# A change to a kernel

A Trainium2 kernel in raw Bass. Each change is traced through the code before it is run; then its result is given, and at the end why.

## The inputs

From the reference program:

~~~python
kernel_name = 'mk_seq_preln_d2_jaxref_r8_31c526'
~~~

The reference program's inputs, by name, type and shape:

~~~text
L0_attn_x: float32 [2, 1024, 128]
L0_attn_Wq: float32 [128, 128]
L0_attn_bq: float32 [128]
L0_attn_Wk: float32 [128, 128]
L0_attn_bk: float32 [128]
L0_attn_Wv: float32 [128, 128]
L0_attn_bv: float32 [128]
L0_attn_Wo: float32 [128, 128]
L0_attn_bo: float32 [128]
L0_ffn_w_gate: float32 [352, 128]
L0_ffn_w_up: float32 [352, 128]
L0_ffn_w_down: float32 [128, 352]
L1_attn_log_A: float32 [128, 32]
L1_attn_B_w: float32 [32, 128]
L1_attn_B_b: float32 [32]
L1_attn_C_w: float32 [32, 128]
L1_attn_C_b: float32 [32]
L1_attn_D_skip: float32 [128]
L1_attn_dt_w: float32 [128, 128]
L1_attn_dt_b: float32 [128]
L1_ffn_gate_w: float32 [128, 8]
L1_ffn_w1: float32 [8, 128, 512]
L1_ffn_b1: float32 [8, 512]
L1_ffn_w2: float32 [8, 512, 128]
L1_ffn_b2: float32 [8, 128]
~~~

## The kernel

This version passes the check below. Parts that the changes do not touch are left out, as marked.

~~~python
from contextlib import ExitStack
import numpy as np
import concourse.bass as bass
from concourse import mybir
F32 = mybir.dt.float32
BF16 = mybir.dt.bfloat16
F32R = mybir.dt.float32r
I32 = mybir.dt.int32
ALU = mybir.AluOpType
ACT = mybir.ActivationFunctionType
AX = mybir.AxisListType
P = 128
BATCH = 2
SEQ = 1024
TOKENS = BATCH * SEQ
D = 128
TILES = TOKENS // P
BANK = 512
# ... lines 19 to 23 left out
PASSES = BATCH * HEADS // QUAD
QC = QUAD * HD
KT = SEQ // P
# ... lines 27 to 29 left out
ATT_SCALE = 1.0 / float(np.sqrt(np.float32(HD)))
VW = 16
STEPS = 2 * KT
MAX_TILES = 2
PASS_TILES = QUAD * KT
# ... lines 35 to 42 left out
RING = 4
QB = 16
NSTATE = 32
ROUNDS = NSTATE // RING
# ... lines 47 to 53 left out
def build_kernel(nc, i, out):
    ctx = ExitStack()
    def sb(name, shape, dt=F32):
        return ctx.enter_context(nc.sbuf_tensor(name, shape, dt))
    def sem(name):
        return ctx.enter_context(nc.semaphore(name))
    with ctx:
        ps = ctx.enter_context(nc.psum_tensor("ps", [P, 8, BANK], F32))
        x = sb("x", [P, TILES, D])
        xc = sb("xc", [P, TILES, D])
        sq = sb("sq", [P, TILES, D])
        xt = sb("xt", [P, TOKENS])
# ... lines 66 to 71 stand in the diff
        wgu_t = sb("wgu_t", [P, 2, FFN])
        wd_t = sb("wd_t", [P, 3, D])
        wdt = sb("wdt", [P, D])
        wbc = sb("wbc", [P, 2, D])
        cols = sb("cols", [P, 4])
        log_a = sb("log_a", [P, NSTATE])
        sel = sb("sel", [P, NSTATE])
        sel_b = sb("sel_b", [P, NSTATE], BF16)
        wgate = sb("wgate", [P, EXPERTS])
        b1r = sb("b1r", [EXPERTS * HT, P])
        b2 = sb("b2", [EXPERTS, D])
# ... lines 83 to 87 left out
        def sb(name, shape, dt=F32):
            return phase.enter_context(nc.sbuf_tensor(name, shape, dt))
        w4 = sb("w4", [P, 4, D])
        perm = sb("perm", [P, 2, P])
        cos = sb("cos", [P, SEQ])
        sin = sb("sin", [P, SEQ])
# ... lines 94 to 101 left out
        vq = [sb(f"vq{n}", [P, KT, QUAD, VW]) for n in range(SETS)]
        v = sb("v", [P, PASSES, KT, QC])
# ... lines 104 to 113 left out
        den = sb("den", [P, BATCH, HEADS * SEQ // P])
        rden = sq[:].rearrange("p (b t) c -> p b (t c)", b=BATCH)
# ... lines 116 to 125 left out
        cbr = sb("cbr", [P, RING, SEQ])
        abar = sb("abar", [P, RING, SEQ])
        hst = sb("hst", [P, RING, SEQ])
        hc = sb("hc", [P, RING, SEQ])
        dtx = sb("dtx", [P, TOKENS])
        ln_u = sb("ln_u", [P, SEQ])
        a_neg = sb("a_neg", [P, NSTATE])
        dt = sb("dt", [P, TOKENS])
        zt = sb("zt", [P, TOKENS])
        bc32 = sb("bc32", [P, 2, TOKENS])
        bcp = sb("bcp", [P, TOKENS], BF16)
        dtb = sb("dtb", [P, 2, KT, D])
        dtxt = sb("dtxt", [P, BATCH, KT, D])
        bt = sb("bt", [P, BATCH, KT, NSTATE])
# ... lines 140 to 162 left out
        o_dram = nc.dram_tensor("o_dram", (PASSES, P, SEQ), F32, kind="Internal").ap()
        c_dram = nc.dram_tensor("c_dram", (EXPERTS, TOKENS), F32, kind="Internal").ap()
        s_dram = nc.dram_tensor("s_dram", (BATCH, NSTATE, SEQ), F32, kind="Internal").ap()
        r_dram = nc.dram_tensor("r_dram", (BATCH, HEADS, SEQ), F32, kind="Internal").ap()
# ... lines 167 to 171 left out
        s_rstd = sem("s_rstd")
# ... lines 173 to 209 left out
        s_res = sem("s_res")
# ... lines 211 to 222 left out
        s_skip = sem("s_skip")
# ... lines 224 to 233 left out
        s_dt = sem("s_dt")
# ... lines 235 to 238 left out
        s_bc = sem("s_bc")
        s_a = sem("s_a")
        s_abar = sem("s_abar")
        s_bb = sem("s_bb")
        s_dxt_ps = sem("s_dxt_ps")
        s_dxt = sem("s_dxt")
        s_dtb = sem("s_dtb")
        s_tdb = sem("s_tdb")
        s_c_out = [sem(f"s_c_out{n}") for n in range(BATCH)]
        s_c = [sem(f"s_c{n}") for n in range(RING)]
        s_dbx = sem("s_dbx")
# ... lines 250 to 256 stand in the diff
        s_ediff = sem("s_ediff")
        s_comb = sem("s_comb")
        s_combt_ps = sem("s_combt_ps")
        s_combt = sem("s_combt")
        s_b2 = sem("s_b2")
        s_l1 = sem("s_l1")
        s_gelu = sem("s_gelu")
        s_l2 = sem("s_l2")
        s_moe = sem("s_moe")
        s_acc = sem("s_acc")
        s_mstep = sem("s_mstep")
# ... lines 268 to 282 left out
            ins.then_inc(s_v1, 1)
            nc.vector.wait_ge(s_v1, count["dve"])
        def pool_step(ins):
            count["pool"] += 1
            ins.then_inc(s_p1, 1)
            nc.gpsimd.wait_ge(s_p1, count["pool"])
        def bc(ap2, n):
            return ap2.unsqueeze(2).to_broadcast([ap2.shape[0], ap2.shape[1], n])
        def inflow_ps(m):
            return ps[:, 2 * (m % 2):2 * (m % 2) + 2, :]
        def turned(m):
# ... lines 294 to 300 stand in the diff
            dve_step(nc.vector.tensor_reduce(stat[:, 0, a:b], x[:, a:b, :], AX.X, ALU.add))
            dve_step(nc.vector.tensor_scalar(stat[:, 1, a:b], stat[:, 0, a:b], 1.0 / D, None, ALU.mult))
            if k % 2:
                nc.vector.wait_ge(s_turned, 4 * k)
            nc.vector.tensor_tensor(xc[:, a:b, :], x[:, a:b, :], bc(stat[:, 1, a:b], D),
                                    ALU.subtract).then_inc(s_centred, 1)
        def norm_dve_var(k, h):
            a, b = h * TILES // 2, (h + 1) * TILES // 2
            nc.vector.wait_ge(s_squared, 2 * k + h + 1)
            nc.vector.tensor_reduce(stat[:, 2, a:b], sq[:, a:b, :], AX.X, ALU.add).then_inc(s_var, 1)
        def norm_dve_scale(k, h):
            a, b = h * TILES // 2, (h + 1) * TILES // 2
            u = 2 * k + h
            nc.vector.wait_ge(s_rstd, u + 1)
            nc.vector.wait_ge(s_centred, u + 1)
            nc.vector.tensor_tensor(xc[:, a:b, :], xc[:, a:b, :], bc(stat[:, 3, a:b], D),
                                    ALU.mult).then_inc(s_normed, 1)
        def norm_dve_b(k, h):
            norm_dve_var(k, h)
            norm_dve_scale(k, h)
# ... lines 321 to 329 left out
        def norm_pool(k, h):
            a, b = h * TILES // 2, (h + 1) * TILES // 2
            u = 2 * k + h
            nc.gpsimd.wait_ge(s_var, u + 1)
            if k:
                nc.gpsimd.wait_ge(s_normed, u - 1)
            pool_step(nc.gpsimd.tensor_scalar(stat[:, 3, a:b], stat[:, 2, a:b], 1.0 / D, EPS, ALU.mult, ALU.add))
            nc.gpsimd.tensor_tensor(stat[:, 3, a:b], stat[:, 3, a:b], expo[:, a:b], ALU.pow).then_inc(s_rstd, 1)
        def turn_pe(k, g, bank=None):
# ... lines 339 to 342 left out
            for j in range(4):
                mm = nc.tensor.transpose(ps[:, bank, j * P:(j + 1) * P], xc[:, 4 * g + j, :], ident[:])
            mm.then_inc(s_turned, 1)
        def turn_act(k, g, bank=None):
# ... lines 347 to 350 left out
            if k == 3:
                nc.scalar.wait_ge(s_skip, BATCH)
            nc.scalar.activation(xt[:, g * BANK:(g + 1) * BANK], ps[:, bank, :], ACT.Copy).then_inc(s_xt, 1)
# ... lines 354 to 357 left out
        def x_half(t, h):
            return t[:, 8 * h:8 * h + 8, :].rearrange("p t c -> p (t c)")
        def quant(n, src, dst, ready, free=None, scaled=None, before_last=None, reduced=None):
# ... lines 361 to 367 left out
            dve_step(nc.vector.tensor_scalar(blk[:, 1], blk[:, 0], 1.0 / 6.0, 1e-12, ALU.mult, ALU.max))
# ... lines 369 to 371 left out
            dve_step(nc.vector.scalar_tensor_tensor(blocks(q), blocks(src), BELOW, bc(blk[:, 2], QB), ALU.mult, ALU.mult))
# ... lines 373 to 376 left out
            dve_step(nc.vector.tensor_scalar(e, e, 1.5, 2.0 ** 22, ALU.max, ALU.mult))
            dve_step(nc.vector.tensor_tensor(q, q, e, ALU.add))
# ... lines 379 to 383 left out
            nc.vector.tensor_tensor(blocks(dst), blocks(q), bc(blk[:, 1], QB), ALU.mult).then_inc(s_quant, 1)
# ... lines 385 to 389 left out
        def _(sp):
# ... lines 391 to 393 left out
            sp.dma_start(ident[:], i["ident"]).then_inc(s_const, 16)
# ... lines 395 to 401 left out
            for b, t in (("bv", bv_all), ("bo", bo_all)):
                sp.dma_start(t[:], i["L0_attn_" + b].rearrange("(o c) -> o c", o=1).to_broadcast([P, D])).then_inc(s_const, 16)
# ... lines 404 to 416 left out
            sp.dma_start(cols[:, 0:1], col("dt_b")).then_inc(s_w34, 16)
            sp.dma_start(cols[:, 3:4], col("D_skip")).then_inc(s_w34, 16)
            for n in range(4):
                rows = slice(NSTATE * n, NSTATE * (n + 1))
                for m, w in enumerate("BC"):
                    sp.dma_start(wbc[rows, m], i[f"L1_attn_{w}_w"]).then_inc(s_w34, 16)
                    sp.dma_start(cols[rows, 1 + m:2 + m], col(w + "_b")).then_inc(s_w34, 16)
# ... lines 424 to 436 left out
            def load_heads(it, p, f):
                for h in range(QUAD):
                    q, k = (t[bass.ds(it, 1), f].rearrange("o n (d h) t -> (o n d) h t", h=QUAD)[0:2 * HD, h]
                            for t in (q_dram, k_dram))
                    sp.dma_start(km[p][32 * h:32 * h + 32, f], k.unsqueeze(0).to_broadcast([2, 2 * HD, BANK])).then_inc(s_qm[p], 16)
                    for a in range(2):
                        sp.dma_start(qm[p][32 * h + 16 * a:32 * h + 16 * a + 16, f],
                                     q[HD * a:HD * a + HD].unsqueeze(0).to_broadcast([2, HD, BANK])).then_inc(s_qm[p], 16)
            def load(it, p):
                for f in range(2):
                    sp.dma_start(qs[p][0:PROD, f], q_dram[bass.ds(it, 1), f].rearrange(
                        "o n (d h) t -> (o n d) (h t)", h=QUAD).unsqueeze(1).to_broadcast([PARTS * HD, PARTS, QUAD * BANK])).then_inc(s_qk[p], 16)
# ... lines 449 to 492 left out
            def load_out(b):
# ... lines 494 to 497 left out
                sp.dma_start(num[:, b * SEQ:(b + 1) * SEQ], rows[:, 0:HD]).then_inc(s_num, 16)
            def load_denominators(b):
# ... lines 500 to 502 left out
                sp.dma_start(rden[:, b], r_dram[b].unsqueeze(1).to_broadcast([HEADS, HD, SEQ])).then_inc(s_num, 16)
# ... lines 504 to 514 left out
            def load_gate(e, p):
                sp.dma_start(gate[:, p], c_dram[bass.ds(e, 1)].to_broadcast([P, TOKENS])).then_inc(s_gate[p], 16)
# ... lines 517 to 519 left out
            def load_c(b, n, slot):
                m = NSTATE * b + n
                if not (isinstance(m, int) and m < RING):
                    sp.wait_ge(s_hc, m - RING + 1)
                sp.dma_start(cbr[:, slot], s_dram[b, bass.ds(n, 1)].to_broadcast([P, SEQ])).then_inc(s_c[slot], 16)
            for b in range(BATCH):
                sp.wait_ge(s_bc, 4 * (b + 1))
                sp.dma_start(s_dram[b], bc32[0:NSTATE, 1, b * SEQ:(b + 1) * SEQ]).then_inc(s_c_out[b], 16)
                if b == 0:
                    sp.wait_ge(s_c_out[0], 16)
                    sp.wait_ge(s_quant, HID_PIECE[3] + 1)
                    for n in range(RING):
                        load_c(0, n, n)
            sp.wait_ge(s_c_out[1], 16)
            for b in range(BATCH):
                with sp.Fori(0 if b else 1, NSTATE // RING) as k:
                    for n in range(RING):
                        load_c(b, RING * k + n, n)
# ... lines 538 to 541 left out
            load_gate(1, 1)
            with sp.Fori(1, EXPERTS // 2) as r:
                for p in range(2):
                    sp.wait_ge(s_moe, 2 + CHUNKS * (2 * r + p - 1))
                    load_expert(2 * r + p, p)
                    load_gate(2 * r + p, p)
            ov = out.rearrange("b (t p) c -> p (b t) c", p=P)
            for c in range(CHUNKS):
                sp.wait_ge(s_final, c + 1)
                sp.dma_start(ov[:, 4 * c:4 * c + 4], x[:, 4 * c:4 * c + 4]).then_inc(s_out, 16)
            sp.wait_ge(s_out, 16 * CHUNKS)
# ... lines 553 to 558 stand in the diff
            for h in range(2):
                norm_pool(0, h)
            pool.wait_ge(s_rstd, 2)
            for n in range(SETS):
                ins = nc.gpsimd.memset(vq[n][:], 1.0)
            pool_step(ins)
            def third_part(u):
                b = u % 2
                pool.wait_ge(s_rest, u + 1)
                pool.wait_ge(s_part2, u + 1)
                nc.gpsimd.tensor_tensor(parts[:, u % CHUNKS, 2], rest[:, b], parts[:, u % CHUNKS, 1], ALU.subtract).then_inc(s_part3, 1)
# ... lines 570 to 591 left out
            norm_pool(1, 0)
            norm_pool(1, 1)
            norm_pool(2, 0)
            norm_pool(2, 1)
            def outflow(b, n, slot, turn):
                m = NSTATE * b + n
                pool.wait_ge(s_scan, m + 1)
                pool.wait_ge(s_c[slot], 16 * (NSTATE // RING * b + turn + 1))
                if not (isinstance(m, int) and m < RING):
                    pool.wait_ge(s_y3, m - RING + 1)
                nc.gpsimd.tensor_tensor(hc[:, slot], hst[:, slot], cbr[:, slot], ALU.mult).then_inc(s_hc, 1)
            def outflows(b, k):
                for n in range(RING):
                    outflow(b, RING * k + n, n, k)
            pool.wait_ge(s_normed, 6)
            for b in range(BATCH):
                pool.wait_ge(s_dt, 2 * (b + 1))
                if b == 0:
                    outflows(0, 0)
                with pool.Fori(0 if b else 1, ROUNDS) as k:
                    outflows(b, k)
            def split_weights(e, p):
                pool.wait_ge(s_w12[p], 16 * (e + 2 - p))
                nc.gpsimd.tensor_tensor(w12_h[:, p], w12[p], zero[:].unsqueeze(2).to_broadcast([P, 2, HIDDEN]),
                                        ALU.subtract).then_inc(s_w_h, 1)
# ... lines 617 to 623 stand in the diff
            norm_pool(3, 1)
            pool.wait_ge(s_rstd, 8)
            split_weights(1, 1)
            with pool.Fori(1, EXPERTS // 2) as k:
                for p in range(2):
                    split_weights(2 * k + p, p)
        @block.scalar
        def _(act):
            for h in range(2):
                norm_act(0, h)
            act.wait_ge(s_wt_ps, 1)
            nc.scalar.activation(wt[:, 0:4, :], ps[:, 4, :], ACT.Copy).then_inc(s_wt, 1)
            nc.scalar.activation(wt[:, 4:6, :], ps[:, 5, 0:2 * D], ACT.Copy).then_inc(s_wt, 1)
            nc.scalar.activation(bperm[:], ps[:, 5, 2 * D:2 * D + 4].rearrange("p (n k) -> p n k", k=2), ACT.Copy).then_inc(s_wt, 1)
            def second_part(u):
                act.wait_ge(s_rest, u + 1)
                nc.scalar.activation(parts[:, u % CHUNKS, 1], rest[:, u % 2], ACT.Copy).then_inc(s_part2, 1)
            turn_act(0, 0)
            turn_act(0, 1)
            for u in range(2 * CHUNKS):
# ... lines 644 to 647 left out
                nc.scalar.activation(parts[:, u % CHUNKS, 0], rot[:, b, 2], ACT.Copy).then_inc(s_part1, 1)
# ... lines 649 to 654 left out
            def one_pass(it, first, between={}):
                for s in range(STEPS):
                    if s in between:
                        between[s]()
                    for j in range(4):
# ... lines 660 to 663 left out
                        nc.scalar.activation(prob[:, n % 8], ps[:, 4 + (first + n) % 3], ACT.Exp,
                                             scale=ATT_SCALE).then_inc(s_exp, 1)
                    if s == KT:
                        evacuate(it, 0)
                evacuate(it, 1)
            def evacuate(it, half):
                act.wait_ge(s_pv, STEPS * it + KT * (half + 1))
                act.wait_ge(s_o_out[half], 16 * (it + 1))
                nc.scalar.activation(o_sb[:, half], ps[:, 7], ACT.Copy).then_inc(s_o, 1)
# ... lines 673 to 678 left out
            def turned_weights():
                act.wait_ge(s_wft_ps, 1)
                nc.scalar.activation(wgu_t[:], ps[:, 1:3, 0:FFN], ACT.Copy).then_inc(s_wft, 1)
                nc.scalar.activation(wd_t[:, 0:2], ps[:, 3, 0:2 * D].rearrange("p (t c) -> p t c", c=D), ACT.Copy).then_inc(s_wft, 1)
                nc.scalar.activation(wd_t[0:FFN - 2 * P, 2], ps[0:FFN - 2 * P, 3, 2 * D:3 * D], ACT.Copy).then_inc(s_wft, 1)
            def turned_x(g, bank):
                act.wait_ge(s_turned, 4 + g + 1)
                act.wait_ge(s_v_ps, 4)
                nc.scalar.activation(xt[:, g * BANK:(g + 1) * BANK], ps[:, bank, :], ACT.Copy).then_inc(s_xt, 1)
            def turned_hidden(g):
                for j in range(3):
# ... lines 690 to 693 left out
                    nc.scalar.activation(hid_t[0:rows, j], ps[0:rows, 4 + j], ACT.Copy).then_inc(s_ht, 1)
            def evacuated(p):
                g, m = divmod(p, 2)
                w = slice(m * 2 * FFN, (m + 1) * 2 * FFN)
# ... lines 698 to 703 left out
                nc.scalar.activation(gu[:, g % 2, 1, w].rearrange("p (t c) -> p t c", c=FFN), ps[:, 2:4, 0:FFN],
                                     ACT.Copy).then_inc(s_silu, 1)
# ... lines 706 to 717 left out
            def z_projected(c):
                w = slice(c * BANK, (c + 1) * BANK)
                act.wait_ge(s_zps, 3 * c + 1)
                nc.scalar.activation(zt[:, w], ps[:, Z_BANK[c]], ACT.Identity, bias=cols[:, 0:1]).then_inc(s_z, 1)
            def softplus_exp(b):
                w = slice(b * SEQ, (b + 1) * SEQ)
                act.wait_ge(s_z, 2 * (b + 1))
                nc.scalar.activation(dt[:, w], zt[:, w], ACT.Abs).then_inc(s_e, 1)
                act.wait_ge(s_e, 2 * b + 1)
                nc.scalar.activation(dt[:, w], dt[:, w], ACT.Exp, scale=-1.0).then_inc(s_e, 1)
            def first_parts(b):
                w = slice(b * SEQ, (b + 1) * SEQ)
                act.wait_ge(s_bc, 4 * (b + 1))
                nc.scalar.activation(bcp[:, w], bc32[:, 0, w], ACT.Copy).then_inc(s_bp, 1)
            def softplus_ln(b):
                w = slice(b * SEQ, (b + 1) * SEQ)
                act.wait_ge(s_u, b + 1)
                if b:
                    act.wait_ge(s_dt, 2 * b)
                nc.scalar.activation(ln_u[:], dtx[:, w], ACT.Ln).then_inc(s_ln, 1)
            def second_parts(b):
                w = slice(b * SEQ, (b + 1) * SEQ)
                act.wait_ge(s_rest3, b + 1)
                nc.scalar.activation(bcp[64:P, w], bc32[64:P, 0, w], ACT.Copy).then_inc(s_bp2, 1)
            def factors(m):
                b, n = divmod(m, NSTATE)
                if m >= RING:
                    act.wait_ge(s_scan, m - RING + 1)
                nc.scalar.activation(abar[:, m % RING], dt[:, b * SEQ:(b + 1) * SEQ], ACT.Exp,
                                     scale=a_neg[:, n:n + 1]).then_inc(s_abar, 1)
            def turned_dtx(b, half):
                act.wait_ge(s_dxt_ps, 3 * b + half + 1)
                nc.scalar.activation(dtxt[:, b, 4 * half:4 * half + 4].rearrange("p k c -> p (k c)"), ps[:, 4 + half],
                                     ACT.Copy).then_inc(s_dxt, 1)
            def turned_b(b):
# ... lines 753 to 758 stand in the diff
                act.wait_ge(s_dxt, 3 * (b + 1))
                if t >= 2:
                    act.wait_ge(s_tdb, t - 1)
                for k in range(KT):
                    ins = nc.scalar.activation(dtb[:, t % 2, k], dtxt[:, b, k], ACT.Copy, scale=bt[:, b, k, n:n + 1])
                    if k % 4 == 3:
                        ins.then_inc(s_dtb, 1)
            evacuated(4)
            norm_act(2, 0)
            for p in range(5, PAIRS):
                evacuated(p)
            act.wait_ge(s_dtw_ps, 1)
            nc.scalar.activation(ssm_t[:], ps[:, 0, 0:3 * D].rearrange("p (t c) -> p t c", c=D), ACT.Copy).then_inc(s_dtw, 1)
            nc.scalar.activation(b1t[:, 0:EXPERTS * HT], ps[:, 0, 3 * D:3 * D + EXPERTS * HT], ACT.Copy).then_inc(s_dtw, 1)
            nc.scalar.activation(sel_b[:], sel[:], ACT.Copy).then_inc(s_selb, 1)
            turn_act(2, 0)
            turn_act(2, 1)
            z_projected(0)
            z_projected(1)
            turned_hidden(2)
            nc.scalar.activation(a_neg[:], log_a[:], ACT.Exp).then_inc(s_a, 1)
            softplus_exp(0)
            first_parts(0)
            turned_hidden(3)
            softplus_ln(0)
            second_parts(0)
            act.wait_ge(s_a, 2)
            act.wait_ge(s_dt, 1)
# ... lines 787 to 792 stand in the diff
            factors(2)
            factors(3)
            scaled(3)
            turn_act(2, 2, 5)
            turn_act(2, 3, 6)
            scaled(4)
            z_projected(2)
            factors(4)
            z_projected(3)
            softplus_exp(1)
            for m in range(5, BATCH * NSTATE):
                if turned(m):
                    scaled(m)
                if m == NSTATE:
                    act.wait_ge(s_dt, 3)
                factors(m)
                if m == 6:
                    softplus_ln(1)
                if m == 10:
# ... lines 812 to 817 stand in the diff
                if m == 22:
                    turned_b(1)
            def turn_and_round(g):
                turn_act(3, g)
                nc.scalar.activation(xh[:, g * BANK:(g + 1) * BANK], ps[:, g], ACT.Copy).then_inc(s_xh, 1)
            act.sem_inc(s_gelu, HT)
            norm_act(3, 0)
            norm_act(3, 1)
            turn_and_round(0)
            turn_and_round(1)
            def unit(k, u):
# ... lines 829 to 832 left out
                for h in range(HT):
# ... lines 834 to 836 left out
                    if h % 2:
                        act.wait_ge(s_gelu, HT * (m + 1) + h + 1)
                        nc.scalar.activation(act_h[:, u % 2, h - 1:h + 1], act_t[:, u % 2, h - 1:h + 1],
                                             ACT.Copy).then_inc(s_act_h, 1)
# ... lines 841 to 846 left out
            for n in range(2):
                act.wait_ge(s_combt_ps, n + 1)
                nc.scalar.activation(comb_t[:, n * SEQ:(n + 1) * SEQ].rearrange("e (g t) -> e g t", t=BANK), ps[0:EXPERTS, 4:6],
                                     ACT.Copy).then_inc(s_combt, 1)
            for c in range(CHUNKS):
                act.wait_ge(s_b2, c + 1)
                nc.scalar.activation(acc[:, c * BANK:(c + 1) * BANK], ps[:, 4 + c % 2], ACT.Copy).then_inc(s_acc, 1)
# ... lines 854 to 863 left out
        def _(dve):
# ... lines 865 to 874 left out
            for u in range(2 * CHUNKS):
# ... lines 876 to 881 left out
                nc.vector.scalar_tensor_tensor(rot[:, b, 0], ps[:, 4 + 2 * b], bperm[:, 0, kind:kind + 1],
                                               cos[:, t0:t0 + BANK], ALU.add, ALU.mult)
                ins = nc.vector.scalar_tensor_tensor(rot[:, b, 1], ps[:, 5 + 2 * b], bperm[:, 1, kind:kind + 1],
                                                     sin[:, t0:t0 + BANK], ALU.add, ALU.mult)
                ins.then_inc(s_rope_read, 1)
                dve.wait_ge(s_rope_read, u + 1)
                nc.vector.tensor_tensor(rot[:, b, 2], rot[:, b, 0], rot[:, b, 1], ALU.add).then_inc(s_rope, 1)
            for g in range(4):
                b, k0 = divmod(4 * g, KT)
                dve.wait_ge(s_v_ps, g + 1)
                for j in range(4):
                    ins = nc.vector.tensor_tensor(v[:, 4 * b:4 * b + 4, k0 + j, :],
                                                  ps[:, g, j * P:(j + 1) * P].rearrange("p (q c) -> p q c", c=QC),
                                                  bv_all[:].rearrange("p (q c) -> p q c", c=QC), ALU.add)
# ... lines 896 to 929 left out
            def attention_out(b):
                w = slice(b * SEQ, (b + 1) * SEQ)
                dve.wait_ge(s_ready, b + 1)
                nc.vector.tensor_tensor(num[:, w], num[:, w], rden[:, b], ALU.mult).then_inc(s_att, 1)
                for g in (2 * b, 2 * b + 1):
                    dve_step(nc.vector.tensor_tensor(x[:, 4 * g:4 * g + 4, :], x[:, 4 * g:4 * g + 4, :],
                                                     bo_all[:].unsqueeze(1).to_broadcast([P, 4, D]), ALU.add))
                    dve.wait_ge(s_y, g + 1)
                    nc.vector.tensor_tensor(x[:, 4 * g:4 * g + 4, :], x[:, 4 * g:4 * g + 4, :],
                                            ps[:, 4 * b + g % 2, :].rearrange("p (t c) -> p t c", c=D), ALU.add).then_inc(s_res, 1)
# ... lines 940 to 943 left out
            dve.wait_ge(s_res, 2)
            norm_dve_a(1, 0)
            quant(0, wf[:], wfq[:], (s_wf, 16 * 5), scaled=lambda: norm_dve_var(1, 0), before_last=lambda: norm_dve_scale(1, 0))
            quant(1, x_half(xc, 0), x_half(sq, 0), (s_normed, 3))
            def hidden(g, halfway=None, **order):
                for m in range(2):
# ... lines 950 to 952 left out
                    w = slice(m * 2 * FFN, (m + 1) * 2 * FFN)
                    dve.wait_ge(s_silu, 2 * p + 2)
                    nc.vector.tensor_tensor(hid[:, g % 2, w], gu[:, g % 2, 0, w], gu[:, g % 2, 1, w],
                                            ALU.mult).then_inc(s_hid, 1)
                quant(HID_PIECE[g], hid[:, g % 2], hid_q[:, g % 2], (s_hid, 2 * g + 2), **order)
            def down(g):
                dve.wait_ge(s_down, g + 1)
                nc.vector.tensor_tensor(x[:, 4 * g:4 * g + 4, :], x[:, 4 * g:4 * g + 4, :],
                                        ps[:, 7].rearrange("p (t c) -> p t c", c=D), ALU.add).then_inc(s_res, 1)
            hidden(0, scaled=lambda: inverse_denominators(1))
            attention_out(1)
            dve.wait_ge(s_res, 4)
            norm_dve_a(1, 1)
            hidden(1, scaled=lambda: norm_dve_var(1, 1), before_last=lambda: norm_dve_scale(1, 1))
            down(0)
            quant(4, x_half(xc, 1), x_half(sq, 1), (s_normed, 4))
            down(1)
            dve.wait_ge(s_res, 6)
            norm_dve_a(2, 0)
            def bc_projected(c):
                w = slice(c * BANK, (c + 1) * BANK)
                for n in range(2):
                    dve.wait_ge(s_zps, 3 * c + n + 2)
                    nc.vector.tensor_scalar(bc32[:, n, w], ps[:, (B_BANK, C_BANK)[n][c]], cols[:, 1 + n:2 + n], None, ALU.add).then_inc(s_bc, 1)
            def softplus_u(b):
                w = slice(b * SEQ, (b + 1) * SEQ)
                dve.wait_ge(s_e, 2 * b + 2)
                nc.vector.tensor_scalar(dtx[:, w], dt[:, w], 1.0, None, ALU.add).then_inc(s_u, 1)
            def b_rest(b):
                w = slice(b * SEQ, (b + 1) * SEQ)
                dve.wait_ge(s_bp, b + 1)
                nc.vector.tensor_tensor(bc32[64:P, 0, w], bc32[64:P, 0, w], bcp[64:P, w], ALU.subtract).then_inc(s_rest3, 1)
            def softplus_lost(b):
                w = slice(b * SEQ, (b + 1) * SEQ)
                dve.wait_ge(s_u, b + 1)
                dve_step(nc.vector.scalar_tensor_tensor(dt[:, w], dtx[:, w], 1.0, dt[:, w], ALU.subtract, ALU.subtract))
            def softplus_dt(b):
                w = slice(b * SEQ, (b + 1) * SEQ)
                dve.wait_ge(s_ln, b + 1)
                dve_step(nc.vector.tensor_tensor(dt[:, w], ln_u[:], dt[:, w], ALU.subtract))
                nc.vector.scalar_tensor_tensor(dt[:, w], zt[:, w], 0.0, dt[:, w], ALU.max, ALU.add).then_inc(s_dt, 1)
            def inflow_factor(b):
                w = slice(b * SEQ, (b + 1) * SEQ)
                dve.wait_ge(s_dt, 2 * b + 1)
                nc.vector.tensor_tensor(dtx[:, w], dt[:, w], xt[:, w], ALU.mult).then_inc(s_dt, 1)
            def b_lost(b):
                w = slice(b * SEQ, (b + 1) * SEQ)
                dve.wait_ge(s_bp2, b + 1)
                nc.vector.tensor_tensor(bcp[96:P, w], bc32[96:P, 0, w], bcp[96:P, w], ALU.subtract).then_inc(s_bp3, 1)
            def inflow(m):
                if turned(m):
                    return
                b = m // NSTATE
                dve.wait_ge(s_bb, m - turned_before(m) + 1)
                nc.vector.tensor_tensor(inflow_ps(m), dtx[:, b * SEQ:(b + 1) * SEQ].rearrange("p (k t) -> p k t", k=2),
                                        inflow_ps(m), ALU.mult).then_inc(s_dbx, 1)
            def scan(m):
                if turned(m):
                    dve.wait_ge(s_tdb, turned_before(m) + 1)
                else:
                    dve.wait_ge(s_dbx, m - turned_before(m) + 1)
                dve.wait_ge(s_abar, m + 1)
                if m >= RING:
# ... lines 1016 to 1033 stand in the diff
            dve.wait_ge(s_a, 1)
            nc.vector.tensor_scalar(a_neg[:], a_neg[:], -1.0, None, ALU.mult).then_inc(s_a, 1)
            dve.wait_ge(s_bc, 4)
            softplus_u(0)
            b_rest(0)
            softplus_lost(0)
            softplus_dt(0)
            inflow_factor(0)
            b_lost(0)
            down(3)
            dve.wait_ge(s_res, 8)
            norm_dve_a(2, 1)
            dve.wait_ge(s_dt, 2)
# ... lines 1047 to 1050 left out
            norm_dve_scale(2, 1)
# ... lines 1052 to 1059 left out
            for m in range(5, BATCH * NSTATE):
                if m == NSTATE:
                    dve.wait_ge(s_dt, 2 * BATCH)
                inflow(m)
                if m == 6:
                    softplus_lost(1)
                scan(m)
                if m == 8:
                    softplus_dt(1)
                if m == 10:
                    inflow_factor(1)
                if m == 13:
                    b_rest(1)
# ... lines 1073 to 1090 stand in the diff
            def next_bias(e, p):
                nc.vector.tensor_scalar(b1_now[:, p], b1t[:, bass.ds(HT * e, HT)], 1.0, None, ALU.mult).then_inc(s_b1_now, 1)
            dve.sem_inc(s_moe, 2)
            dve.wait_ge(s_dtw, 2)
            next_bias(0, 0)
            next_bias(1, 1)
            def second_parts(k, u):
                m = UNITS * k + u
                for h in (0, 2):
                    dve.wait_ge(s_act_h, 2 * m + h // 2 + 1)
                    nc.vector.tensor_tensor(act_l[:, u % 2, h:h + 2], act_t[:, u % 2, h:h + 2],
# ... lines 1102 to 1110 left out
            l_e = lg[:].unsqueeze(3).to_broadcast(shape)
            l_j = lg[:].unsqueeze(2).to_broadcast(shape)
            nc.vector.tensor_tensor(gt[:], l_j, l_e, ALU.is_gt)
            dve_step(nc.vector.tensor_tensor(eq[:], l_j, l_e, ALU.is_equal))
            dve_step(nc.vector.tensor_tensor(eq[:], eq[:], tri[:].unsqueeze(1).to_broadcast(shape), ALU.mult))
            dve_step(nc.vector.tensor_tensor(gt[:], gt[:], eq[:], ALU.add))
            dve_step(nc.vector.tensor_reduce(rank[:], gt[:], AX.X, ALU.add))
# ... lines 1118 to 1120 left out
            dve_step(nc.vector.tensor_tensor(rank[:], lg[:], is01[:, 1], ALU.mult))
            dve_step(nc.vector.tensor_reduce(top[:, 1], rank[:], AX.X, ALU.add))
# ... lines 1123 to 1125 left out
            dve_step(nc.vector.tensor_scalar(top[:, 4], top[:, 3], 1.0, None, ALU.add))
            dve_step(nc.vector.reciprocal(top[:, 4], top[:, 4]))
            dve_step(nc.vector.tensor_tensor(top[:, 5], top[:, 3], top[:, 4], ALU.mult))
            for n in range(2):
                ins = nc.vector.tensor_tensor(is01[:, n], is01[:, n], bc(top[:, 4 + n], EXPERTS), ALU.mult)
            dve_step(ins)
            nc.vector.tensor_tensor(comb[:], is01[:, 0], is01[:, 1], ALU.add).then_inc(s_comb, 1)
            def combine(k, u):
                m = UNITS * k + u
                e, c = divmod(u, CHUNKS)
                w = slice(c * BANK, (c + 1) * BANK)
# ... lines 1137 to 1140 left out
                nc.vector.tensor_tensor(term[:], ps[:, 6 + u % 2], gate[:, e, w], ALU.mult).then_inc(s_term, 1)
                dve.wait_ge(s_term, m + 1)
                nc.vector.tensor_tensor(acc[:, w], acc[:, w], term[:], ALU.add).then_inc(s_moe, 1)
            def add_experts(c):
                dve.wait_ge(s_back, c + 1)
                nc.vector.tensor_tensor(x[:, 4 * c:4 * c + 4, :], x[:, 4 * c:4 * c + 4, :],
                                        ps[:, 4 + c % 2].rearrange("p (t c) -> p t c", c=D), ALU.add).then_inc(s_final, 1)
# ... lines 1148 to 1171 left out
        def _(pe):
            pe.wait_ge(s_const, 16 * N_CONST)
            for n, (w, order) in enumerate(((0, 0), (0, 1), (1, 0), (1, 1), (2, 2), (3, 2))):
                nc.tensor.matmul(ps[:, 4 + n // 4, (n % 4) * D:(n % 4 + 1) * D], w4[:, w, :],
                                 ident[:] if order == 2 else perm[:, order],
                                 start=True, stop=True, is_transpose=True)
# ... lines 1178 to 1183 left out
            for u in range(2 * CHUNKS):
# ... lines 1185 to 1191 left out
                for n in range(2):
                    mm = nc.tensor.matmul(ps[:, 4 + 2 * (u % 2) + n], wt[:, 2 * kind + n, :],
                                          xt[:, c * BANK:(c + 1) * BANK], start=True, stop=True)
                mm.then_inc(s_proj, 1)
            for g in range(4):
                pe.wait_ge(s_xt, 4)
                for j in range(4):
                    t = 4 * g + j
                    mm = nc.tensor.matmul(ps[:, g, j * P:(j + 1) * P], xt[:, t * P:(t + 1) * P], wt[:, 4, :],
# ... lines 1201 to 1210 left out
            def score_pair(it, p, u):
                half, qt, kk, pair = u // 16, u % 16 // 4, u % 4 // 2, u % 2
                pe.wait_ge(s_max, 32 * it + u - 1)
                for n in range(2):
                    rows = slice(32 * (2 * pair + n), 32 * (2 * pair + n + 1))
# ... lines 1216 to 1225 left out
            def one_pass(it, p, first, more, loads=None, between={}):
                for s in range(STEPS):
                    if s in between:
                        between[s]()
                    half, kt = divmod(s, KT)
# ... lines 1231 to 1252 left out
            def products(it, p, s):
                half, kt = divmod(s, KT)
# ... lines 1255 to 1259 left out
                for j in range(QUAD):
                    mm = nc.tensor.matmul(ps[32 * j:32 * j + VW, 7], vq[p][:, kt, j, :], prob[:, (4 * s + j) % 8],
                                          start=(kt == 0), stop=(kt == KT - 1))
# ... lines 1263 to 1280 left out
            def turn_weights():
                pe.wait_ge(s_quant, 1)
                pe.wait_ge(s_res, 2)
                for n in range(2):
                    for j in range(3):
                        rows = min(P, FFN - j * P)
                        nc.tensor.transpose(ps[:, 1 + n, j * P:j * P + rows], wfq[0:rows, (3 * n + j) * D:(3 * n + j + 1) * D],
                                            ident[0:rows, 0:rows])
                for j in range(3):
                    rows = min(P, FFN - j * P)
                    mm = nc.tensor.transpose(ps[0:rows, 3, j * D:(j + 1) * D], wfq[:, 6 * D + j * P:6 * D + j * P + rows], ident[:])
                mm.then_inc(s_wft_ps, 1)
            def turn_x(g, bank):
                for j in range(4):
                    mm = nc.tensor.transpose(ps[:, bank, j * P:(j + 1) * P], sq[:, 4 * g + j, :], ident[:])
                mm.then_inc(s_turned, 1)
            def gate_up(p):
                if p % 4 == 0:
                    pe.wait_ge(s_xt, 4 + p // 2 + 2)
                for n in range(2):
                    if p:
                        pe.wait_ge(s_silu, 2 * p - 1 + n)
                    for t in range(2):
                        mm = nc.tensor.matmul(ps[:, 2 * n + t, 0:FFN], xt[:, (2 * p + t) * P:(2 * p + t + 1) * P],
                                              wgu_t[:, n, :], start=True, stop=True)
                    mm.then_inc(s_gu, 1)
            def turn_hidden(g):
                pe.wait_ge(s_quant, HID_PIECE[g] + 1)
                for j in range(3):
# ... lines 1310 to 1312 left out
                    for t in range(4):
                        mm = nc.tensor.transpose(ps[0:rows, 4 + j, t * P:(t + 1) * P],
                                                 hid_q[:, g % 2, t * FFN + j * P:t * FFN + j * P + rows], ident[:])
                    mm.then_inc(s_ht_ps, 1)
            def down(g):
                pe.wait_ge(s_ht, 3 * g + 3)
                if g:
                    pe.wait_ge(s_res, 4 + g)
# ... lines 1321 to 1339 left out
            pe.wait_ge(s_res, 4)
# ... lines 1341 to 1351 left out
            nc.tensor.transpose(ps[:, 0, 0:D], wdt[:], ident[:])
            for n in range(2):
                nc.tensor.transpose(ps[:, 0, (n + 1) * D:(n + 2) * D], wbc[:, n], ident[:])
            nc.tensor.transpose(ps[:, 0, 3 * D:3 * D + EXPERTS * HT], b1r[:],
                                ident[0:EXPERTS * HT, 0:EXPERTS * HT]).then_inc(s_dtw_ps, 1)
            def project(c):
                pe.wait_ge(s_xt, 8 + c // 2 * 2 + 2)
                for n, bank in enumerate((Z_BANK[c], B_BANK[c], C_BANK[c])):
# ... lines 1360 to 1368 left out
                    nc.tensor.matmul(ps[:, bank], ssm_t[:, n], xt[:, c * BANK:(c + 1) * BANK],
# ... lines 1370 to 1381 left out
            def fill(m):
                b, n = divmod(m, NSTATE)
                if m >= 2:
                    pe.wait_ge(s_scan, m - 1)
                if turned(m):
                    t = turned_before(m)
                    for k in range(KT):
                        if k % 4 == 0:
                            pe.wait_ge(s_dtb, 2 * t + k // 4 + 1)
                        mm = nc.tensor.transpose(ps[:, 2 * (m % 2) + k // 4, k % 4 * P:(k % 4 + 1) * P], dtb[:, t % 2, k], ident[:])
                    mm.then_inc(s_tdb, 1)
                else:
                    pick = sel_b[:, n:n + 1].to_broadcast([P, P])
                    for k in range(2):
                        mm = nc.tensor.matmul(ps[:, 2 * (m % 2) + k], pick, bcp[:, b * SEQ + k * BANK:b * SEQ + (k + 1) * BANK],
                                              start=True, stop=True)
                    mm.then_inc(s_bb, 1)
            def turn_dtx(b):
                pe.wait_ge(s_dt, 2 * (b + 1))
                for half in range(2):
                    for k in range(4 * half, 4 * half + 4):
                        mm = nc.tensor.transpose(ps[:, 4 + half, k % 4 * P:(k % 4 + 1) * P],
                                                 dtx[:, b * SEQ + k * P:b * SEQ + (k + 1) * P], ident[:])
                    mm.then_inc(s_dxt_ps, 1)
            def turn_b(b):
                if b:
                    pe.wait_ge(s_dxt, 3 * b + 1)
                for k in range(KT):
# ... lines 1410 to 1431 stand in the diff
            turn_dtx(0)
            turn_b(0)
            fill(2)
            pe.wait_ge(s_dxt, 3)
            turn_pe(2, 2, 5)
            turn_pe(2, 3, 6)
            fill(3)
            project(2)
            fill(4)
            project(3)
            for m in range(LAG + 1, BATCH * NSTATE):
                if m == NSTATE:
                    pe.wait_ge(s_bp3, 2)
                fill(m)
                if m == LAG + 1:
                    pe.wait_ge(s_z, CHUNKS)
                    pe.wait_ge(s_bc, 2 * CHUNKS)
                    total(0)
                total(m - LAG)
                if m == 18:
# ... lines 1452 to 1463 stand in the diff
                nc.tensor.matmul(dst, w_l, r_h, start=start, stop=False)
                nc.tensor.matmul(dst, w_h, r_l, start=False, stop=False)
                return nc.tensor.matmul(dst, w_h, r_h, start=False, stop=stop)
            def first_product(k, u):
                m = UNITS * k + u
                e, c = divmod(u, CHUNKS)
                w = slice(c * BANK, (c + 1) * BANK)
                if c == 0:
                    pe.wait_ge(s_w_l, 2 * k + e + 1)
                for h in range(HT):
                    pe.wait_ge(s_gelu, HT * m + h + 1)
                    cols = slice(h * P, (h + 1) * P)
                    split_product(ps[:, h], w12_h[:, e, 0, cols], w12_l[:, e, 0, cols], xh[:, w], xl[:, w],
                                  True, True).then_inc(s_l1, 1)
            def second_product(k, u):
# ... lines 1479 to 1481 left out
                for h in range(HT):
                    if h % 2 == 0:
                        pe.wait_ge(s_act_l, 2 * m + h // 2 + 1)
                    cols = slice(h * D, (h + 1) * D)
                    mm = split_product(ps[:, 6 + u % 2], w12_h[:, e, 1, cols], w12_l[:, e, 1, cols],
                                       act_h[:, u % 2, h], act_l[:, u % 2, h], h == 0, h == HT - 1)
                mm.then_inc(s_l2, 1)
            def turn_back(c):
# ... lines 1490 to 1492 left out
                for j in range(4):
                    mm = nc.tensor.transpose(ps[:, 4 + c % 2, j * P:(j + 1) * P], acc[:, c * BANK + j * P:c * BANK + (j + 1) * P], ident[:])
# ... lines 1495 to 1498 left out
            pe.wait_ge(s_scan, BATCH * NSTATE)
            for t in range(TILES):
                pe.wait_ge(s_xt, 12 + t // 4 + 1)
                mm = nc.tensor.matmul(ps[:, 4, t * EXPERTS:(t + 1) * EXPERTS], xt[:, t * P:(t + 1) * P], wgate[:],
# ... lines 1503 to 1510 left out
            for n in range(2):
                if n:
                    pe.wait_ge(s_combt, n)
                for t in range(8 * n, 8 * n + 8):
                    mm = nc.tensor.transpose(ps[0:EXPERTS, 4 + t // 4 % 2, (t % 4) * P:(t % 4 + 1) * P], comb[:, t, :], ident[:])
# ... lines 1516 to 1542 left out
def constants():
    f32 = np.float32
    inv = f32(1.0) / np.power(f32(10000.0), np.arange(0, HD, 2, dtype=f32) / f32(HD)).astype(f32)
    ang = (np.arange(SEQ, dtype=f32)[:, None] * inv[None, :]).astype(f32).astype(np.float64)
# ... lines 1547 to 1552 left out
    sel = np.zeros((P, NSTATE), f32)
    for part in (0, 64, 96):
        sel[part + np.arange(NSTATE), np.arange(NSTATE)] = 1
    tri = np.tril(np.ones((EXPERTS, EXPERTS), f32), -1)
    return {
        "ident": np.eye(P, dtype=f32),
# ... lines 1559 to 1564 left out
def kernel(**inputs):
# ... lines 1566 to 1573 left out
    out = nc.dram_tensor("out_x", (BATCH, SEQ, D), F32, kind="ExternalOutput").ap()
# ... lines 1575 to 1577 left out
~~~

## The check

Each version is built for the chip and then run in the instruction-level simulator with its race detector on. The run must end, and the outputs must be finite and agree with the reference within bounds. A version can fail by a data race, a semaphore race, a deadlock, NaN or inf, wrong values, a read of memory that it has not written, or a refusal by the build. The simulator fills memory that was never written with NaN and refuses most reads of bytes that still belong to an earlier tile. The race detector takes semaphore waits and drains, with what follows from them, as order. Queue order serves between TensorE's matmuls and transposes, except in the row-tile case below; on another engine it does not order a compute instruction's write after an earlier compute instruction's read, whatever the distance. It also counts as data races, when nothing orders them, two engines on one PSUM bank and 32-partition quadrant, reads included; two matmuls from different row tiles of one tiling mode into one bank and quadrant; and two Pool instructions in which different Q7 cores both read or both write the same 16 partitions, the cores being counted from each operand's start partition. A wait on an engine's compute instruction covers its earlier compute instructions. Most reads of SBUF or PSUM bytes last written under another tensor's name are refused, padding included.

## Change 1, to the kernel above

~~~diff
--- before.py
+++ after.py
@@ -66,6 +66,7 @@
         ident = sb("ident", [P, P])
         stat = sb("stat", [P, 4, TILES])
         zero = sb("zero", [P, 2])
+        none_b = sb("none_b", [P, 2], BF16)
         expo = sb("expo", [P, TILES])
         wf = sb("wf", [P, WF])
         wfq = sb("wfq", [P, WF])
@@ -250,7 +251,6 @@
         s_scan = sem("s_scan")
         s_hc = sem("s_hc")
         s_y3 = sem("s_y3")
-        s_yt = sem("s_yt")
         s_selb = sem("s_selb")
         s_lgps = sem("s_lgps")
         s_diff = sem("s_diff")
@@ -294,7 +294,7 @@
             return m >= TURNED_FROM and (m % 4 != 2 if m < 12 else m % 3 != 0)
         def turned_before(m):
             return sum(turned(j) for j in range(m))
-        Y_BANK, BT_BANK = (4, 5, 2, 3), (6, 4)
+        BT_BANK = (6, 4)
         Z_BANK, B_BANK, C_BANK = (3, 3, 4, 6), (2, 2, 7, 4), (1, 1, 5, 7)
         def norm_dve_a(k, h):
             a, b = h * TILES // 2, (h + 1) * TILES // 2
@@ -553,6 +553,7 @@
         @block.gpsimd
         def _(pool):
             nc.gpsimd.memset(zero[:], 0.0)
+            nc.gpsimd.memset(none_b[:], 0.0)
             nc.gpsimd.memset(fill[:, 0], 0.0)
             nc.gpsimd.memset(fill[:, 1], 1.0).then_inc(s_fill, 1)
             pool_step(nc.gpsimd.memset(expo[:], -0.5))
@@ -617,7 +618,7 @@
                 pool.wait_ge(s_w_h, e + 1)
                 nc.gpsimd.tensor_tensor(w12_l[:, p], w12[p], w12_h[:, p].bitcast(F32), ALU.subtract).then_inc(s_w_l, 1)
             pool.wait_ge(s_hc, BATCH * NSTATE)
-            pool.wait_ge(s_skip, BATCH)
+            pool.wait_ge(s_res, 8 + BATCH)
             split_weights(0, 0)
             pool.wait_ge(s_w_l, 1)
             norm_pool(3, 0)
@@ -753,6 +754,10 @@
                 act.wait_ge(s_dxt_ps, 3 * b + 3)
                 nc.scalar.activation(bt[:, b].rearrange("p k n -> p (k n)"), ps[:, BT_BANK[b], 0:KT * NSTATE],
                                      ACT.Copy).then_inc(s_dxt, 1)
+            def skipped(b):
+                w = slice(b * SEQ, (b + 1) * SEQ)
+                act.wait_ge(s_dt, 2 * b + 1)
+                nc.scalar.activation(zt[:, w], xt[:, w], ACT.Copy, scale=cols[:, 3:4]).then_inc(s_skip, 1)
             def scaled(m):
                 b, n = divmod(m, NSTATE)
                 t = turned_before(m)
@@ -787,6 +792,7 @@
             factors(0)
             norm_act(2, 1)
             factors(1)
+            skipped(0)
             turned_dtx(0, 0)
             turned_dtx(0, 1)
             turned_b(0)
@@ -812,6 +818,8 @@
                     first_parts(1)
                 if m == 14:
                     second_parts(1)
+                if m == 16:
+                    skipped(1)
                 if m == 20:
                     turned_dtx(1, 0)
                     turned_dtx(1, 1)
@@ -1016,18 +1024,11 @@
                     dve.wait_ge(s_hc, m - RING + 1)
                 nc.vector.tensor_tensor_scan(hst[:, m % RING], abar[:, m % RING], inflow_ps(m).rearrange("p k t -> p (k t)"),
                                              0.0, ALU.mult, ALU.add).then_inc(s_scan, 1)
-            def skip(b):
-                w = slice(b * SEQ, (b + 1) * SEQ)
+            def add_scanned(b):
                 dve.wait_ge(s_y3, NSTATE * (b + 1))
-                nc.vector.scalar_tensor_tensor(zt[:, w].rearrange("p (k t) -> p k t", k=2),
-                                               xt[:, w].rearrange("p (k t) -> p k t", k=2), cols[:, 3:4],
-                                               ps[:, 6:8], ALU.mult, ALU.add).then_inc(s_skip, 1)
-            def add_scanned(b):
-                for g in (2 * b, 2 * b + 1):
-                    dve.wait_ge(s_yt, g + 1)
-                    nc.vector.tensor_tensor(x[:, 4 * g:4 * g + 4, :], x[:, 4 * g:4 * g + 4, :],
-                                            ps[:, Y_BANK[g]].rearrange("p (t c) -> p t c", c=D), ALU.add).then_inc(s_res, 1)
-                dve.wait_ge(s_res, 8 + 2 * (b + 1))
+                nc.vector.tensor_tensor(x_half(x, b), x_half(x, b), ps[:, 6:8].rearrange("p k t -> p (k t)"),
+                                        ALU.add).then_inc(s_res, 1)
+                dve.wait_ge(s_res, 8 + b + 1)
             hidden(2, halfway=lambda: norm_dve_var(2, 0), reduced=lambda: norm_dve_scale(2, 0), free=(s_ht_ps, 3),
                    scaled=lambda: bc_projected(0), before_last=lambda: bc_projected(1))
             hidden(3, free=(s_ht_ps, 6), before_last=lambda: down(2))
@@ -1073,18 +1074,16 @@
                 if m == 18:
                     b_lost(1)
                 if m == NSTATE + 2:
-                    skip(0)
-            add_scanned(0)
+                    add_scanned(0)
             norm_dve_a(3, 0)
-            skip(BATCH - 1)
             norm_dve_var(3, 0)
+            norm_dve_scale(3, 0)
             add_scanned(1)
             def lower_x(c):
                 w = slice(c * BANK, (c + 1) * BANK)
                 dve.wait_ge(s_xh, c + 1)
                 nc.vector.tensor_tensor(xl[:, w], xt[:, w], xh[:, w].bitcast(F32), ALU.subtract).then_inc(s_xl, 1)
             norm_dve_a(3, 1)
-            norm_dve_scale(3, 0)
             norm_dve_b(3, 1)
             lower_x(0)
             lower_x(1)
@@ -1410,22 +1409,25 @@
                     mm = nc.tensor.transpose(ps[:, BT_BANK[b], k * NSTATE:(k + 1) * NSTATE],
                                              bc32[0:NSTATE, 0, b * SEQ + k * P:b * SEQ + (k + 1) * P], ident[0:NSTATE, 0:NSTATE])
                 mm.then_inc(s_dxt_ps, 1)
+            def clear_total(b):
+                if b:
+                    pe.wait_ge(s_res, 8 + b)
+                for k in range(2):
+                    nc.tensor.matmul(ps[:, 6 + k], none_b[:, 0:1].to_broadcast([P, P]), bcp[:, b * SEQ + k * BANK:b * SEQ + (k + 1) * BANK],
+                                     start=True, stop=False)
             def total(m):
                 b, n = divmod(m, NSTATE)
                 pe.wait_ge(s_hc, m + 1)
-                if n == 0 and b:
-                    pe.wait_ge(s_skip, b)
-                for k in range(2):
-                    mm = nc.tensor.matmul(ps[:, 6 + k], ident[:], hc[:, m % RING, k * BANK:(k + 1) * BANK],
-                                          start=(n == 0), stop=(n == NSTATE - 1))
+                if n == 0:
+                    clear_total(b)
+                    pe.wait_ge(s_skip, b + 1)
+                    for k in range(KT):
+                        nc.tensor.matmul(ps[:, 6 + k // 4, k % 4 * P:(k % 4 + 1) * P], zt[:, b * SEQ + k * P:b * SEQ + (k + 1) * P], ident[:],
+                                         start=False, stop=False, is_transpose=True)
+                for k in range(KT):
+                    mm = nc.tensor.matmul(ps[:, 6 + k // 4, k % 4 * P:(k % 4 + 1) * P], hc[:, m % RING, k * P:(k + 1) * P], ident[:],
+                                          start=False, stop=(n == NSTATE - 1 and k % 4 == 3), is_transpose=True)
                 mm.then_inc(s_y3, 1)
-            def turn_y(b):
-                pe.wait_ge(s_skip, b + 1)
-                for g in (2 * b, 2 * b + 1):
-                    for j in range(4):
-                        t = 4 * g + j
-                        mm = nc.tensor.transpose(ps[:, Y_BANK[g], j * P:(j + 1) * P], zt[:, t * P:(t + 1) * P], ident[:])
-                    mm.then_inc(s_yt, 1)
             LAG = RING
             fill(0)
             fill(1)
@@ -1452,12 +1454,9 @@
                     turn_dtx(1)
                 if m == 20:
                     turn_b(1)
-                if m == NSTATE + 8:
-                    turn_y(0)
             for m in range(BATCH * NSTATE - LAG, BATCH * NSTATE):
                 total(m)
-            turn_y(1)
-            pe.wait_ge(s_res, 12)
+            pe.wait_ge(s_res, 8 + BATCH)
             turn_pe(3, 0)
             turn_pe(3, 1)
             def split_product(dst, w_h, w_l, r_h, r_l, start, stop):
~~~

### Trace

1. Hunks in order.
- SBUF gains `none_b` [P,2] bf16.
- `s_yt` goes.
- `Y_BANK` (4,5,2,3) goes.
- Pool memsets `none_b`.
- The Pool wait before `split_weights(0, 0)` changes from `s_skip` 2 to `s_res` 10.
- ACT gains `skipped(b)`, which writes `zt` from `xt` scaled by `cols[:, 3:4]` and increments `s_skip`.
- It is called after `factors(1)` and at m == 16.
- DVE `skip` goes; `add_scanned` reads banks 6 and 7 directly into `x`, with one `s_res` increment per batch.
- The DVE tail: `add_scanned(0)` moves into the loop at m == 34, and `norm_dve_scale(3, 0)` moves ahead of `add_scanned(1)`.
- PE gains `clear_total`, and `total` now accumulates transposes of `zt` and `hc`; `turn_y` goes.
- The final PE wait on `s_res` drops from 12 to 10.

2. Is `none_b` written before its read? Pool memsets it at its start. `total(0)` first does `pe.wait_ge(s_hc, m + 1)`, and `s_hc` comes from a later Pool instruction, which covers the memset. The broadcast stationary operand has the same form and dtype as `pick` from `sel_b`, and `bcp` is bf16 too, so the operands are legal.

3. Can `bcp` bring NaN or a race into the zero product? `first_parts(b)` writes all 128 partitions. `second_parts` and `b_lost` then rewrite partitions from 64 and from 96. For b = 1, `pe.wait_ge(s_bp3, 2)` at m == 32 precedes `total(32)` at m = 36. For b = 0 the half was written before the fills that read it; the exact wait is in left-out lines.

4. Does the ACT `skipped(b)` overwrite `zt` too early? Readers of `zt` are the ACT Abs and DVE `softplus_dt`. Its wait is `s_dt` >= 2b+1, that is 1 or 3, and `softplus_dt` increments exactly to those values. Abs is covered by `act.wait_ge(s_e, 2 * b + 1)`. The read of `xt` follows ACT's own writes in `turn_act(2, g)`: DVE waited on `s_ln`, a later ACT instruction, before raising `s_dt`, so that read-after-write is ordered as well. A per-partition scale with Copy is already the form in `scaled`.

5. Accumulation in banks 6 and 7. `clear_total` issues one `start=True` matmul per bank over all 512 columns, setting every bit while writing 0. Afterwards 8 transposes of `zt` and 8 per state of `hc` use `start=False`. The Trainium skill's PSUM page says that transposes of 1- or 2-byte elements never accumulate, and reports an fp32 transpose as setting its bits. These are fp32, so that warning does not reach them; it does not state outright that an fp32 transpose adds. Layout: block k lands at bank 6 + k//4, column (k%4)*128, as [token, channel]; `x_half(x, b)` is 1024 contiguous elements of tiles 8b to 8b+7, so the indices match.

6. Does the batch turnover hang? `clear_total(1)` waits for `s_res` 9. DVE reaches `add_scanned(0)` after `scan(34)` and wants `s_y3` 32, made by `total(31)` in the PE trip m = 35. That trip's `fill(35)` needs `s_scan` 34, already there. DVE then raises `s_res` to 9. PE trip m = 36 needs `s_scan` 35, also there, then `total(32)` gets its 9, and `s_skip` 2 came from ACT at m == 16. No cycle here.

7. How many `s_res` increments exist before the tail? `attention_out` gives 2 for each of two batches, so 4. `down(0)` to `down(3)` give 4 more: 8, agreeing with `dve.wait_ge(s_res, 8)` after `down(3)`. `add_scanned(0)` makes 9, and only `add_scanned(1)` makes 10.

8. Now the DVE tail with the moved line. The new order is `norm_dve_a(3, 0)`, `norm_dve_var(3, 0)`, `norm_dve_scale(3, 0)`, `add_scanned(1)`. In `norm_dve_scale(3, 0)`, u = 6, so `nc.vector.wait_ge(s_rstd, u + 1)` wants 7. Who supplies the seventh? The printed incrementer of `s_rstd` is `norm_pool`, once per call. Calls (0,0), (0,1), (1,0), (1,1), (2,0), (2,1) give 6. The seventh is `norm_pool(3, 0)`.

9. Where does Pool stand? Its stream is `pool.wait_ge(s_hc, BATCH * NSTATE)`, then `pool.wait_ge(s_res, 8 + BATCH)`, then `split_weights(0, 0)`, `pool.wait_ge(s_w_l, 1)`, and only then `norm_pool(3, 0)`. The `s_res` wait needs 10, and by step 7 the tenth increment sits in `add_scanned(1)`, behind the DVE's `s_rstd` wait.
The cycle is closed: DVE waits for `s_rstd` 7 with `s_res` at 9; Pool waits for `s_res` 10 with `s_rstd` at 6. In the old code Pool waited on `s_skip` 2, raised by `skip(BATCH - 1)` ahead of every `norm_dve_scale(3, ...)`, so the two could meet.

10. Could anything else release it? PE, after `total(63)`, stops at `pe.wait_ge(s_res, 8 + BATCH)`. ACT after `norm_act(3, 0)` needs `s_centred` for half 1, which DVE issues in `norm_dve_a(3, 1)`, later still. Neither printed stream raises `s_res` or `s_rstd`.

11. Remaining: reuse of the phase's memory. `s_res` 10 implies `s_y3` 64, covering PE reads of `zt`, `hc` and `bcp`, so that replacement wait is strong enough; it is simply placed in front of what DVE now needs first. `turn_act(3, g)` rewriting `xt` is covered because ACT passed `s_dxt_ps` for batch 1, behind PE's `s_dt` 4.

12. Weighing. Whether fp32 transposes add in place is a lesser uncertainty that could only give wrong values at the end of a run. The cycle of steps 8 and 9 depends on no timing and occurs on every schedule, before any output is written. The forecast is a deadlock between DVE and Pool after the last scan.

Verdict before the run: it deadlocks (chance of passing: 3 in 100).

### Result

The version deadlocked.

~~~text
DeadlockException: Deadlock detected!
simulate(): machine quiescent with 5 timeline(s) still parked — deadlock:
  Core 0: DVE waits for PL, PL waits for DVE.
  The program has branches, so an instruction said to be still to come may never run.
  Core 0: DVE is stuck at I-4549 (EventSemaphore, just before kernel.py:316): s_rstd (Sem106) is 6 and must be >= 7. PL I-927 (TensorTensor, kernel.py:337) would add 1, but comes 5 instructions after I-918, where PL is stuck; 1 more instruction would add to it.
  Core 0: PL is stuck at I-918 (EventSemaphore, just before kernel.py:616): s_res (Sem154) is 9 and must be >= 10. DVE I-4552 (TensorTensor, kernel.py:1029) would add 1, but comes 2 instructions after I-4549, where DVE is stuck.
  Core 0: ACT is stuck at I-2961 (EventSemaphore, just before kernel.py:329): s_centred (Sem103) is 7 and must be >= 8. DVE I-4559 (TensorTensor, kernel.py:305) would add 1, but comes 6 instructions after I-4549, where DVE is stuck.
  Core 0: SP is stuck at I-647 (DMACopy, kernel.py:539): s_combt (Sem208) is 0 and must be >= 2. ACT I-3009 (Activation, kernel.py:857) would add 1, but comes 32 instructions after I-2961, where ACT is stuck; 1 more instruction would add to it.
  Core 0: PE is stuck at I-8920 (EventSemaphore, just before kernel.py:344): s_res (Sem154) is 9 and must be >= 10. DVE I-4552 (TensorTensor, kernel.py:1029) would add 1, but comes 2 instructions after I-4549, where DVE is stuck.
~~~

## Trying a fix

Steps 8 and 9 found it: DVE I-4549 wants `s_rstd` 7 from `norm_pool(3, 0)`, while PL I-918 wants `s_res` 10 from `add_scanned(1)`. Putting `norm_pool(3, 0)` before Pool's `s_res` wait breaks the cycle and keeps the early scale.

~~~diff
--- before.py
+++ after.py
@@ -619,8 +619,9 @@
                 nc.gpsimd.tensor_tensor(w12_l[:, p], w12[p], w12_h[:, p].bitcast(F32), ALU.subtract).then_inc(s_w_l, 1)
             pool.wait_ge(s_hc, BATCH * NSTATE)
+            norm_pool(3, 0)
+            pool.wait_ge(s_rstd, 7)
             pool.wait_ge(s_res, 8 + BATCH)
             split_weights(0, 0)
             pool.wait_ge(s_w_l, 1)
-            norm_pool(3, 0)
             norm_pool(3, 1)
             pool.wait_ge(s_rstd, 8)
~~~

`norm_pool(3, 0)` needs `s_var` 7 and `s_normed` 5, both raised before DVE stops. It supplies `s_rstd` 7, so DVE reaches `add_scanned(1)` and raises `s_res` to 10, which frees Pool and PE. `stat` is outside the reused phase memory, and the weight split keeps its own wait. The remaining risk is what the deadlock hid: whether fp32 transposes add in banks 6 and 7, and races in the tail. Passing is likely. Chance of passing: 82 in 100.

The patched version passed the check.

The run confirms that the cycle is gone and that the outputs agree; the patched version was not run on a chip. It cures the fault and keeps the early `norm_dve_scale(3, 0)`. The added `pool.wait_ge(s_rstd, 7)` is implied by `s_res` 10, since DVE passes the same count first. Moving `norm_dve_scale(3, 0)` behind `add_scanned(1)` would open the cycle too (not run), giving up the early scale.

## Why change 1 failed

The rule comes from the code and the message: an engine's stream passes a wait only when the count is reached, so two streams that each hold the other's next increment behind their own wait never move. The earlier kernel was protected because Pool waited for `s_skip`, raised by `skip(BATCH - 1)` before any scale of norm 3.

A chip would hang too (not run): the waits are real semaphore waits, and the Trainium skill's page on debugging hangs lists unsatisfiable semaphore waits as a cause.

The trace in hindsight. Steps 7 to 9 decided it, and the message bears out their counts. Step 10 rightly placed ACT at `s_centred` and PE at `s_res`.

Step 3 left one wait on `bcp` to left-out lines. The doubt of step 5, whether an fp32 transpose with `start=False` adds onto PSUM, is not settled by the deadlock; the patched version leaves those lines alone and passes, which settles it for the simulator only. Step 6 is borne out: `s_res` 9 shows that `add_scanned(0)` ran, and PE, stuck only at the `s_res` 10 wait behind `total(63)`, had passed the batch turnover.

The reason that step 11 gives for `xt` covers the reads by PE and DVE. The new read by ACT itself in `skipped(1)` is covered instead by `nc.scalar.wait_ge(s_skip, BATCH)` in `turn_act`, which the change leaves in place.

To carry over. When a wait is retargeted to a semaphore raised later on another engine, or a wait is moved ahead of an increment that another engine needs, list for both streams what stands between each wait and the increment that the other needs, with the counts at that point.
